# A change to a kernel

A Trainium2 kernel in raw Bass. Each change is traced through the code before it is run; then its result is given, and at the end why.

## The inputs

From the reference program:

~~~python
kernel_name = 'mk_hybrid_d1_jaxref_r8_07c625'
~~~

The reference program's inputs, by name, type and shape:

~~~text
L0_attn_a_x: float32 [16, 256, 128]
L0_attn_a_wq: float32 [128, 128]
L0_attn_a_wk: float32 [128, 128]
L0_attn_a_wv: float32 [128, 128]
L0_attn_b_w_q: float32 [16, 64, 128]
L0_attn_b_w_k: float32 [16, 64, 128]
L0_attn_b_w_v: float32 [16, 64, 128]
L0_attn_b_w_o: float32 [1024, 128]
L0_ffn_W1: float32 [8, 128, 512]
L0_ffn_b1: float32 [8, 512]
L0_ffn_W2: float32 [8, 512, 128]
L0_ffn_b2: float32 [8, 128]
L0_ffn_Wr: float32 [128, 8]
L0_ffn_br: float32 [8]
~~~

## The kernel

This version passes the check below. Parts that the changes do not touch are left out, as marked.

~~~python
from contextlib import ExitStack
import numpy as np
import concourse.bass as bass
from concourse import mybir
F32 = mybir.dt.float32
F32R = mybir.dt.float32r
BF16 = mybir.dt.bfloat16
I32 = mybir.dt.int32
ALU = mybir.AluOpType
ACT = mybir.ActivationFunctionType
AX = mybir.AxisListType
P = 128
NB, M, D = 16, 256, 128
TPB = M // P
NT = NB * TPB
H, DK = 16, 64
NPAIR = H // 2
E, F = 8, 512
FC = F // P
GROUPS = 2
GB = NB // GROUPS
GT = GB * TPB
NJ = GT + E - 1
NL = GROUPS * NJ
W1W = F + FC
W2W = FC * D + D
RING = 4
EPS = 1e-5
SCALE_A = float(1.0 / np.sqrt(np.float32(D)))
SCALE_B = float(1.0 / np.sqrt(np.float32(DK)))
MASKED, HIGHEST = -3.0e38, 3.4e38
YCHUNKS = ((0, 6), (6, 12), (12, 18), (18, NJ))
XCHUNKS = ((0, 4), (4, NJ))
C_ID, C_UP, C_ONE = 0, P, 2 * P
C_ZERO, C_MASK = 3 * P, 4 * P
C_E8 = 5 * P
C_SCAN = C_E8 + E
C_TILE = C_SCAN + E * GT
C_W = C_TILE + NJ * E
def one_pass(ap):
    return ap.bitcast(F32R)
def ds(i, n=1):
    return bass.ds(i, n)
def fixed(v):
    return isinstance(v, int)
def wait(eng, sem, value):
    if not fixed(value) or value > 0:
        eng.wait_ge(sem, value)
def turns(eng, body, first, last, n=2):
    assert first % n == 0 and last % n == 0
    with eng.Fori(first // n, last // n) as turn:
        for u in range(n):
            body(turn * n + u, u)
def peeled(body, first, last, n=2):
    for s in range(first, last):
        body(s, s % n)
def head_at(h):
    return h ^ 1
V_TURNS = {0: (0, 0), 2: (1, 0), 4: (0, 1), 9: (1, 1)}
def expert_steps(eng, step):
    second = NJ // RING * RING
    peeled(step, 0, 2 * RING, RING)
    turns(eng, step, 2 * RING, second, RING)
    peeled(step, second, second + RING, RING)
    turns(eng, step, second + RING, NL // RING * RING, RING)
    peeled(step, NL // RING * RING, NL + 5, RING)
def has(b, n=NB):
    return not fixed(b) or 0 <= b < n
def build(nc, x, wqk_a, wv_a, rope, w_q, w_k, wv_b, w_o, W1, b1t, W2, b2, Wr, br, cst, out):
    ctx = ExitStack()
    with ctx:
        def sb(name, shape, dt=F32):
            return ctx.enter_context(nc.sbuf_tensor(name, shape, dt))
        def sem(name):
            return ctx.enter_context(nc.semaphore(name))
        xs_dram = [nc.dram_tensor(f"xs_dram{g}", [P * NJ, D], F32, kind="Internal").ap() for g in range(GROUPS)]
        ys_dram = [nc.dram_tensor(f"ys_dram{g}", [P * NJ, D], F32, kind="Internal").ap() for g in range(GROUPS)]
        X = sb("X", [P, NT, D])
        CST = sb("CST", [P, C_W])
        ident = CST[:, C_ID:C_ID + P]
        upperb = sb("upperb", [P, P], BF16)
        onesb = sb("onesb", [P, P], BF16)
        half = sb("half", [P, TPB])
        WQK = sb("WQK", [P, 4, D])
        WVA = sb("WVA", [P, D])
        ROPE = sb("ROPE", [P, 2, 2 * M])
        QKh, QKl = (sb(n, [P, H, D]) for n in ("QKh", "QKl"))
        WVBh, WVBl = (sb(n, [P, H * DK]) for n in ("WVBh", "WVBl"))
        WO = sb("WO", [P, NPAIR, D])
        W1S = sb("W1S", [P, E, W1W])
        W2S = sb("W2S", [P, E, W2W])
        WRS = sb("WRS", [P, E])
        BRS = sb("BRS", [P, E])
        LN = {}
        for n in "AFB":
            LN[n] = {
                "stats": sb(f"stats{n}", [P, 2, TPB, 6]), "mv": sb(f"mv{n}", [P, 2, TPB, 2]),
                "var": sb(f"var{n}", [P, 2, TPB]), "rstd": sb(f"rstd{n}", [P, 2, TPB]),
                "out": LN["A"]["out"] if n == "B" else sb(f"ln{n}", [P, 2, TPB, D]),
                "s_stats": sem(f"ln{n}_stats"), "s_mv": sem(f"ln{n}_mv"), "s_var": sem(f"ln{n}_var"),
                "s_rstd": sem(f"ln{n}_rstd"), "s_out": sem(f"ln{n}_out"),
            }
        TOK = sb("TOK", [P, NT, D])
        XY = sb("XY", [P, NL, D])
        lent = XY[:, NJ:NL, :].rearrange("p j d -> p (j d)")
        xs1 = sb("xs1", [P, 2, D])
        w1b1 = sb("w1b1", [P, 2, W1W])
        xnT = sb("xnT", [P, 2, M])
        rot = w1b1[:, :, 0:2 * M]
        qks = lent[:, 4 * TPB * M:4 * TPB * M + 2 * M]
# ... lines 111 to 114 left out
        pTa = lent[:, 2 * TPB * M:4 * TPB * M].rearrange("p (a b m) -> p a b m", a=2, b=TPB)
        xh, xl = (sb(n, [P, 2, M]) for n in ("xh", "xl"))
        g0 = lent[:, 2 * H * DK:2 * H * DK + 2 * P].rearrange("p (a q) -> p a q", a=2)
        gh, gl = (sb(n, [P, 2, P]) for n in ("gh", "gl"))
# ... lines 119 to 121 left out
        pT1 = lent[:, 2 * H * DK + 2 * P:2 * H * DK + 4 * P].rearrange("p (a q) -> p a q", a=2)
        vh, vl = (sb(n, [P, 2, H * DK]) for n in ("vh", "vl"))
        v1 = lent[:, 0:2 * H * DK].rearrange("p (a c) -> p a c", a=2)
        yT = sb("yT", [P, 2, NPAIR, M])
        WQB = yT[0:DK, 0, :, :].rearrange("p a (c d) -> p (a c) d", c=2)
        WKB = yT[0:DK, 1, :, :].rearrange("p a (c d) -> p (a c) d", c=2)
        WVB = pb.rearrange("p a b -> p (a b)")[:, 0:H * DK]
# ... lines 129 to 132 left out
        LG = sb("LG", [P, NT, E])
        GATE = sb("GATE", [P, NT])
        POS = sb("POS", [P, NT], I32)
        TE = sb("TE", [P, NL], I32)
# ... lines 137 to 158 left out
        PS = ctx.enter_context(nc.psum_tensor("PS", [P, 8, 512], F32))
# ... lines 160 to 167 left out
        r_xT_ps, r_xT, r_tok, r_lg_ps, r_lg = (sem("r_" + n) for n in ("xT_ps", "xT", "tok", "lg_ps", "lg"))
# ... lines 169 to 177 left out
        b_comb, b_xT_ps, b_xT, b_xl, b_v_ps, b_v, b_vl, b_out_ps, b_x = (
            sem("b_" + n) for n in ("comb", "xT_ps", "xT", "xl", "v_ps", "v", "vl", "out_ps", "x"))
        b_g_ps, b_g, b_gl, b_s_ps, b_nb, b_exp, b_rinv, b_p, b_pT_ps, b_pTh, b_pT, b_av, b_y = (
            sem("b_h" + n) for n in ("g_ps", "g", "gl", "s_ps", "nb", "exp", "rinv", "p", "pT_ps", "pTh", "pT", "av", "y"))
        dve_waited, pool_waited = sem("dve_waited"), sem("pool_waited")
        x_done, s_out = sem("x_done"), sem("out_stored")
        block = ctx.enter_context(nc.Block())
        @block.sync
        def _(sp):
# ... lines 187 to 226 left out
            for q in range(8):
                sp.wait_ge(x_done, q + 1)
                sp.dma_start(ov[:, 4 * q:4 * q + 4, :], X[:, 4 * q:4 * q + 4, :]).then_inc(s_out, 16)
            sp.wait_ge(s_out, 8 * 16)
        @block.gpsimd
        def _(pool):
            nc.gpsimd.memset(XY[:, 0:NJ, :], 0.0).then_inc(s_zero, 1)
            pool.wait_ge(s_castb, 1)
            def rstd(ln, n, slot):
                pool.wait_ge(ln["s_var"], n + 1)
                nc.gpsimd.tensor_tensor(ln["rstd"][:, slot, :], ln["var"][:, slot, :], half[:, :],
                                        ALU.pow).then_inc(ln["s_rstd"], 1)
            def scatter(k, t):
                tile = GT * (k % GROUPS) + t
                nc.gpsimd.indirect_dma_start(
                    out=xs_dram[k % GROUPS], out_offset=bass.IndirectOffsetOnAxis(ap=POS[:, tile:tile + 1], axis=0),
                    in_=TOK[:, tile, :], in_offset=None).then_inc(scattered[k], 16)
            def before_scatters(k):
                pool.wait_ge(r_step, STEPS * (k + 1))
                pool.wait_ge(r_tok, GB * (k + 1))
                if k < GROUPS:
                    pool.wait_ge(s_xs0, 32)
                else:
                    for c in range(len(XCHUNKS)):
                        pool.wait_ge(xs_in[k - GROUPS][c], 16)
            def gather(k, t):
                tile = GT * (k % GROUPS) + t
                nc.gpsimd.indirect_dma_start(
                    out=TOK[:, tile, :], out_offset=None, in_=ys_dram[k % GROUPS],
                    in_offset=bass.IndirectOffsetOnAxis(ap=POS[:, tile:tile + 1], axis=0)
                ).then_inc(gathered[k] if k < 3 else last_gathered[t // 4], 16)
            def attn_a(s, u):
                if has(s):
                    rstd(LN["A"], s, u)
                if has(s - 4):
                    rstd(LN["F"], s - 4, u)
                b = s - 1
                if has(b):
                    pool.wait_ge(a_qks, b + 1)
                    wait(pool, a_rope, b)
                    if fixed(b) and b == 0:
                        pool.wait_ge(s_wa, 48)
                    nc.gpsimd.tensor_tensor(rot[:, 1, :], qks[:, :], ROPE[:, 1, :], ALU.mult).then_inc(a_sin, 1)
            peeled(attn_a, 0, 8)
            turns(pool, attn_a, 8, 14)
            for s in range(14, NB + 5):
                attn_a(s, s % 2)
                if s == 14:
# ... lines 275 to 283 left out
            def attn_b(s, u, more=None):
                hb, fb = s - 1, s - 2
                for h in range(H):
                    b, hh = (hb, h - 2) if h >= 2 else (fb, h - 2 + H)
                    if has(b):
                        pool.wait_ge(b_rinv, b * H + (hh + 1))
                        pool.sem_inc(pool_waited)
                        nc.gpsimd.tensor_scalar(pb[:, hh % 4, 0:P], pb[:, hh % 4, 0:P], rib[:, hh % 4, 0:1], 1.0,
                                                ALU.mult, ALU.mult)
                        nc.gpsimd.tensor_scalar(pb[:, hh % 4, P:3 * P], pb[:, hh % 4, P:3 * P], rib[:, hh % 4, 1:2],
                                                1.0, ALU.mult, ALU.mult).then_inc(b_p, 1)
                    if h == 11 and has(fb):
                        rstd(LN["F"], fb + NB, u)
                    if h == 6 and has(s):
                        rstd(LN["B"], s, u)
                    if more is not None:
                        more(h)
            def gather1(h):
                if h == 0:
                    pool.wait_ge(ys_out[1], 16 * len(YCHUNKS))
                gather(1, h)
            def scatter2(h):
                if h == 0:
                    before_scatters(2)
                scatter(2, h)
# ... lines 309 to 324 left out
        def _(act):
            def router_copies(n, tile, slot, bank):
                act.wait_ge(LN["F"]["s_out"], n + 1)
                nc.scalar.copy(TOK[:, ds(tile, TPB), :], LN["F"]["out"][:, slot, :, :]).then_inc(r_tok, 1)
                act.wait_ge(r_xT_ps, n + 1)
                wait(act, r_lg_ps, n - 1)
                nc.scalar.copy(fT[:, slot, :], PS[:, bank, 0:M]).then_inc(r_xT, 1)
            def attn_a(s, u):
                v = (u + 1) % 2
                b = s - 1
                if has(b):
                    act.wait_ge(a_xT_ps, b + 1)
                    wait(act, a_v_ps, b - 1)
                    nc.scalar.copy(xnT[:, v, :], PS[:, 4, 0:M]).then_inc(a_xT, 1)
                b = s - 5
                if has(b):
                    router_copies(b, TPB * b, v, 7)
                b = s - 3
                if has(b):
                    act.wait_ge(a_pT_ps, b + 1)
                    wait(act, a_out_ps, b - 1)
                    nc.scalar.copy(pTa[:, v, :, :], PS[:, 3, :].rearrange("p (t m) -> p t m", t=TPB)).then_inc(a_pT, 1)
                b = s - 1
                if has(b):
                    act.wait_ge(a_qk_ps, b + 1)
                    wait(act, a_sin, b)
                    nc.scalar.copy(qks[:, :], PS[:, 1, :]).then_inc(a_qks, 1)
                b = s - 2
                if has(b):
# ... lines 354 to 362 left out
                if has(b):
                    act.wait_ge(a_v_ps, b + 1)
                    wait(act, a_out_ps, b - 1)
                    nc.scalar.copy(va[:, v, :, :], PS[:, 5, 0:TPB * D].rearrange("p (t d) -> p t d", t=TPB)).then_inc(a_v, 1)
            def route(k):
                act.wait_ge(r_step, STEPS * k + SHIFT_STEP)
                nc.scalar.activation(r_ex[:, :, :], r_sh[:, :, :], ACT.Exp).then_inc(r_exp, 1)
            def experts(layer):
                n0 = NL * layer
                def ring(j):
                    return n0 if fixed(j) and j < 2 else n0 + (j - 1)
                def step(s, u):
                    w, v = u % 2, (u + 1) % 2
                    j = s - 2
                    if has(j, NL):
                        act.wait_ge(f_xT_ps, n0 + (j + 1))
                        wait(act, f_h_ps, ring(j))
                        nc.scalar.copy(xsT[:, w, :], PS[:, 2 + w, 0:P]).then_inc(f_xT, 1)
                    j = s - 3
                    if has(j, NL):
# ... lines 383 to 389 left out
            def attn_b(s, u):
                hb, fb, v = s - 1, s - 2, (u + 1) % 2
                for h in range(H):
                    if h % 2 == 0:
                        b, hh = (hb, h - 5) if h >= 5 else (fb, h - 5 + H)
                        if has(b):
                            pair = hh // 2
                            act.wait_ge(b_av, b * H + (hh + 1))
                            if pair == 0:
                                wait(act, b_out_ps, b - 1)
                            nc.scalar.copy(yT[:, v if b is hb else u, pair, :],
                                                  PS[:, 7, 0:M]).then_inc(b_y, 1)
                    if has(hb):
                        cnt = hb * H + h
                        act.wait_ge(b_g_ps, cnt + 1)
                        wait(act, b_s_ps, cnt - 1)
                        nc.scalar.copy(one_pass(gh[:, h % 2, :]), PS[:, 4 + h % 2, P:M])
                        nc.scalar.copy(g0[:, h % 2, :], PS[:, 4 + h % 2, 0:P]).then_inc(b_g, 1)
                        if h in V_TURNS:
                            i, c = V_TURNS[h]
                            act.wait_ge(b_v_ps, hb * 4 + (2 * c + i + 1))
                            if h == 0:
                                wait(act, b_av, (hb - 1) * H)
                            to = (one_pass(vh[:, v, :]), v1[:, v, :])[i]
                            nc.scalar.copy(to[:, c * 512:c * 512 + 512], PS[:, 6, :]).then_inc(b_v, 1)
                    b, hh = (hb, h - 3) if h >= 3 else (fb, h - 3 + H)
                    if has(b):
                        cnt = b * H + hh
                        act.wait_ge(b_pT_ps, cnt + 1)
                        wait(act, b_av, cnt - 1)
                        nc.scalar.copy(one_pass(pTh[:, hh % 2, :]), PS[:, 2 + hh % 2, 0:M]).then_inc(b_pTh, 1)
                    b, hh = (hb, h - 1) if h >= 1 else (fb, H - 1)
                    if has(b):
                        cnt = b * H + hh
                        act.wait_ge(b_nb, cnt + 1)
                        wait(act, b_pT_ps, cnt - 3)
                        wait(act, b_rinv, cnt - 3)
                        r = hh % 4
                        nc.scalar.activation(pb[:, r, 0:P], PS[:, hh % 2, 0:P], ACT.Exp, bias=nbb[:, r, 0:1],
                                             scale=-1.0, accum_out=rsb[:, r, 0:1])
                        nc.scalar.activation(pb[:, r, P:3 * P], PS[:, hh % 2, P:3 * P], ACT.Exp, bias=nbb[:, r, 1:2],
                                             scale=-1.0, accum_out=rsb[:, r, 1:2]).then_inc(b_exp, 1)
                    if h == 11 and has(s):
                        act.wait_ge(b_xT_ps, s + 1)
                        wait(act, b_s_ps, (s - 1) * H)
                        nc.scalar.copy(one_pass(xh[:, u, :]), PS[:, 6, 0:M])
                        nc.scalar.copy(xnT[:, u, :], PS[:, 6, 0:M]).then_inc(b_xT, 1)
                    if h == 13 and has(fb):
                        router_copies(fb + NB, TPB * fb, u, 6)
            peeled(attn_a, 0, 8)
            turns(act, attn_a, 8, 14)
            route(0)
            turns(act, attn_a, 14, 16)
            peeled(attn_a, 16, NB + 5)
            route(1)
            for q in range(4):
                act.wait_ge(b_qk_ps, q + 1)
                nc.scalar.copy(one_pass(QKh[:, 4 * q:4 * q + 4, :]),
                               PS[:, q, :].rearrange("p (h d) -> p h d", h=4)).then_inc(b_qk, 1)
            act.wait_ge(s_wb, 64)
            nc.scalar.copy(one_pass(WVBh[:, :]), WVB).then_inc(b_wv, 1)
            experts(0)
            peeled(attn_b, 0, 1)
# ... lines 453 to 461 left out
        def _(dve):
# ... lines 463 to 466 left out
            def bn_stats(ln, n, tile, slot):
                dve.sem_inc(dve_waited)
                for i in range(TPB):
                    last = nc.vector.bn_stats(ln["stats"][:, slot, i, :], X[:, ds(tile + i), :])
                last.then_inc(ln["s_stats"], 1)
            def bn_aggr(ln, n, slot):
                dve.wait_ge(ln["s_stats"], n + 1)
                dve.sem_inc(dve_waited)
                for i in range(TPB):
                    last = nc.vector.bn_aggr(ln["mv"][:, slot, i, :], ln["stats"][:, slot, i, :])
                last.then_inc(ln["s_mv"], 1)
            def norm_var(ln, n, slot):
                dve.wait_ge(ln["s_mv"], n + 1)
                nc.vector.tensor_scalar(ln["var"][:, slot, :], ln["mv"][:, slot, :, 1], EPS, None,
                                        ALU.add).then_inc(ln["s_var"], 1)
            def norm_stats(ln, n, tile, slot):
                bn_stats(ln, n, tile, slot)
                bn_aggr(ln, n, slot)
                norm_var(ln, n, slot)
            def norm_apply(ln, n, tile, slot):
                dve.wait_ge(ln["s_rstd"], n + 1)
                for i in range(TPB):
                    last = nc.vector.tensor_scalar(ln["out"][:, slot, i, :], X[:, ds(tile + i), :],
                                                   ln["mv"][:, slot, i, 0:1], ln["rstd"][:, slot, i:i + 1],
                                                   ALU.subtract, ALU.mult)
                last.then_inc(ln["s_out"], 1)
            def logits(n, tile, bank):
                dve.wait_ge(r_lg_ps, n + 1)
                nc.vector.tensor_tensor(LG[:, ds(tile, TPB), :],
                                        PS[:, bank, M:M + TPB * E].rearrange("p (t e) -> p t e", t=TPB),
                                        BRS[:, None, :].to_broadcast([P, TPB, E]), ALU.add).then_inc(r_lg, 1)
            def attn_a(s, u):
                v = (u + 1) % 2
# ... lines 500 to 512 left out
                if has(s):
                    if not fixed(s) or s >= 2:
                        dve.wait_ge(a_xT_ps, s - 1)
                    norm_stats(LN["A"], s, TPB * s, u)
                if has(b):
                    dve.wait_ge(a_x, b + 1)
                    wait(dve, r_tok, b - 1)
                    norm_stats(LN["F"], b, TPB * b, u)
                b = s - 3
                if has(b):
# ... lines 523 to 556 left out
            def route(k):
# ... lines 558 to 561 left out
                def then(ins):
                    done[0] += 1
                    ins.then_inc(r_step, 1)
                    dve.wait_ge(r_step, done[0])
                def over_e(ap):
                    return ap.unsqueeze(2).to_broadcast([P, GT, E])
                dve.wait_ge(r_lg, GB * (k + 1))
                then(nc.vector.reduce_max(r_mx[:, :], lg, AX.X))
                then(nc.vector.tensor_tensor(r_sh[:, :, :], lg, over_e(r_mx[:, :]), ALU.subtract))
# ... lines 571 to 615 left out
            def experts(layer):
                n0 = NL * layer
                def ring(j):
                    return n0 if fixed(j) and j < 2 else n0 + (j - 1)
                def step(s, u):
                    v, w, r = (u + 1) % 2, u % 2, u % RING
# ... lines 622 to 630 left out
                    if has(j, NL):
# ... lines 632 to 638 left out
                        nc.vector.tensor_copy(w1b1[:, w, :], W1S[:, ds(e), :])
                        wait(dve, f_y, n0 if fixed(j) and j < RING else n0 + (j - (RING - 1)))
                        nc.vector.tensor_copy(w2b2[:, (u - 2) % RING, :], W2S[:, ds(e), :]).then_inc(f_w, 1)
                    j = s
                    if has(j, NL):
                        for kk in range(GROUPS):
                            for c, (j0, _) in enumerate(XCHUNKS):
                                if fixed(j) and j == (kk * NJ if kk else j0):
                                    dve.wait_ge(xs_in[GROUPS * layer + kk][c], 16)
                        wait(dve, f_xT_ps, ring(j))
                        nc.vector.tensor_copy(xs1[:, w, :], XY[:, ds(j), :]).then_inc(f_in, 1)
                expert_steps(dve, step)
            def combine(tile, s_inc):
                for i in range(TPB):
                    last = nc.vector.scalar_tensor_tensor(
                        out=X[:, ds(tile + i), :], in0=TOK[:, ds(tile + i), :], scalar=GATE[:, ds(tile + i)],
                        in1=X[:, ds(tile + i), :], op0=ALU.mult, op1=ALU.add)
                if s_inc is not None:
                    last.then_inc(s_inc, 1)
            def attn_b(s, u):
                hb, fb, v = s - 1, s - 2, (u + 1) % 2
                for h in range(H):
                    b, hh = (hb, h - 2) if h >= 2 else (fb, h - 2 + H)
                    if has(b):
                        cnt = b * H + hh
                        dve.wait_ge(b_exp, cnt + 1)
                        wait(dve, b_p, cnt - 3)
                        nc.vector.reciprocal(rib[:, hh % 4, :], rsb[:, hh % 4, :]).then_inc(b_rinv, 1)
                    b, hh = (hb, h - 1) if h >= 1 else (fb, H - 1)
                    if has(b):
                        cnt = b * H + hh
                        dve.wait_ge(b_s_ps, cnt + 1)
                        dve.sem_inc(dve_waited)
                        for c0, c1, m in ((0, P, C_MASK), (P, 3 * P, C_ZERO)):
                            ps = PS[:, hh % 2, c0:c1]
                            last = nc.vector.tensor_tensor_reduce(
                                ps, ps, CST[:, m:m + c1 - c0], -SCALE_B, HIGHEST, ALU.add, ALU.min,
                                nbb[:, hh % 4, c0 // P:c0 // P + 1])
                        last.then_inc(b_nb, 1)
                    if has(hb):
                        dve.wait_ge(b_g, hb * H + (h + 1))
                        nc.vector.tensor_tensor(one_pass(gl[:, h % 2, :]), PS[:, 4 + h % 2, P:M], gh[:, h % 2, :],
                                                ALU.subtract).then_inc(b_gl, 1)
                    b, hh = (hb, h - 3) if h >= 3 else (fb, h - 3 + H)
                    if has(b):
                        cnt = b * H + hh
                        dve.wait_ge(b_pTh, cnt + 1)
                        nc.vector.tensor_tensor(one_pass(pTl[:, hh % 2, :]), PS[:, 2 + hh % 2, 0:M], pTh[:, hh % 2, :],
                                                ALU.subtract)
                        nc.vector.tensor_copy(pT1[:, hh % 2, :], PS[:, 2 + hh % 2, M:3 * P]).then_inc(b_pT, 1)
                    if h in (0, 4) and has(hb):
                        dve.wait_ge(b_v, hb * 4 + (h // 2 + 1))
                        c = slice(h // 4 * 512, h // 4 * 512 + 512)
                        nc.vector.tensor_tensor(one_pass(vl[:, v, c]), PS[:, 6, :], vh[:, v, c],
                                                ALU.subtract).then_inc(b_vl, 1)
                    if h == 8 and has(fb):
                        dve.wait_ge(b_out_ps, fb + 1)
                        nc.vector.tensor_tensor(X[:, ds(TPB * fb, TPB), :],
                                                PS[:, 6, 0:TPB * D].rearrange("p (t d) -> p t d", t=TPB),
                                                X[:, ds(TPB * fb, TPB), :], ALU.add).then_inc(b_x, 1)
                    if h == 9 and has(fb):
                        dve.wait_ge(b_x, fb + 1)
                        dve.wait_ge(r_tok, fb + (NB - 1))
                        bn_stats(LN["F"], fb + NB, TPB * fb, u)
                    if h == 10 and has(fb):
                        bn_aggr(LN["F"], fb + NB, u)
                    if h == 11 and has(fb):
                        norm_var(LN["F"], fb + NB, u)
                    if h == 12 and has(fb):
                        norm_apply(LN["F"], fb + NB, TPB * fb, u)
                    if h == 15 and has(fb):
                        logits(fb + NB, TPB * fb, 6)
                    if h == 3 and has(s):
                        if fixed(s) and s in (0, GB):
                            dve.wait_ge(gathered[s // GB], 16 * GT)
                        combine(TPB * s, b_comb)
                    if h == 4 and has(s):
                        dve.wait_ge(b_comb, s + 1)
                        wait(dve, b_xT_ps, s - 1)
                        bn_stats(LN["B"], s, TPB * s, u)
                    if h == 5 and has(s):
                        bn_aggr(LN["B"], s, u)
                    if h == 6 and has(s):
                        norm_var(LN["B"], s, u)
                    if h == 8 and has(s):
                        norm_apply(LN["B"], s, TPB * s, u)
                    if h == 12 and has(s):
                        dve.wait_ge(b_xT, s + 1)
                        nc.vector.tensor_tensor(one_pass(xl[:, u, :]), PS[:, 6, 0:M], xh[:, u, :],
                                                ALU.subtract).then_inc(b_xl, 1)
            peeled(attn_a, 0, 8)
            turns(dve, attn_a, 8, 14)
            route(0)
            turns(dve, attn_a, 14, 16)
            peeled(attn_a, 16, NB + 5)
            route(1)
            for q in range(4):
                dve.wait_ge(b_qk, q + 1)
                nc.vector.tensor_tensor(one_pass(QKl[:, 4 * q:4 * q + 4, :]),
                                        PS[:, q, :].rearrange("p (h d) -> p h d", h=4),
                                        QKh[:, 4 * q:4 * q + 4, :], ALU.subtract).then_inc(b_qkl, 1)
            dve.wait_ge(b_wv, 1)
            nc.vector.tensor_tensor(one_pass(WVBl[:, :]), WVB, WVBh[:, :], ALU.subtract).then_inc(b_qkl, 1)
            experts(0)
            peeled(attn_b, 0, 1)
# ... lines 744 to 753 left out
            for q in range(8):
                if q >= 4:
                    dve.wait_ge(last_gathered[q - 4], 64)
                for b in range(2):
                    combine(4 * q + TPB * b, x_done if b == 1 else None)
        @block.tensor
        def _(pe):
            mm, tr = nc.tensor.matmul, nc.tensor.transpose
            def split(ps, lhs, rhs):
                mm(ps, one_pass(lhs[0]), one_pass(rhs[0]), start=True, stop=False)
                mm(ps, one_pass(lhs[0]), one_pass(rhs[1]), start=False, stop=False)
                return mm(ps, one_pass(lhs[1]), one_pass(rhs[0]), start=False, stop=True)
            def router_T(n, slot, bank):
                pe.wait_ge(LN["F"]["s_out"], n + 1)
                for i in range(TPB):
                    last = tr(PS[:, bank, i * P:(i + 1) * P], LN["F"]["out"][:, slot, i, :], ident)
                last.then_inc(r_xT_ps, 1)
            def router(n, slot, bank):
                pe.wait_ge(r_xT, n + 1)
                for i in range(TPB):
                    last = mm(PS[:, bank, M + i * E:M + (i + 1) * E], fT[:, slot, i * P:(i + 1) * P], WRS[:, :],
                              start=True, stop=True)
                last.then_inc(r_lg_ps, 1)
            def attn_a(s, u):
                v = (u + 1) % 2
                b = s - 1
                if has(b):
                    pe.wait_ge(LN["A"]["s_out"], b + 1)
                    wait(pe, a_xT, b)
                    for i in range(TPB):
                        last = tr(PS[:, 4, i * P:(i + 1) * P], LN["A"]["out"][:, v, i, :], ident)
                    last.then_inc(a_xT_ps, 1)
                b = s - 5
                if has(b):
                    if fixed(b) and b == 0:
                        pe.wait_ge(s_wr, 32)
                    wait(pe, r_lg, b)
                    router_T(b, v, 7)
                b = s - 3
                if has(b):
                    pe.wait_ge(a_exp, b + 1)
                    wait(pe, a_pT, b)
                    for kc in range(TPB):
                        for i in range(TPB):
                            last = tr(PS[:, 3, kc * M + i * P:kc * M + (i + 1) * P],
                                      pa[:, v, i, kc * P:(kc + 1) * P], ident)
                    last.then_inc(a_pT_ps, 1)
                b = s - 1
                if has(b):
# ... lines 803 to 807 left out
                    for i in range(2):
                        for w in range(2):
                            last = mm(PS[:, i, w * M:(w + 1) * M], WQK[:, 2 * w + i, :], xnT[:, v, :],
                                      start=True, stop=True)
                    last.then_inc(a_qk_ps, 1)
# ... lines 813 to 821 left out
                if has(b):
                    wait(pe, a_v, b)
                    for i in range(TPB):
                        last = mm(PS[:, 5, i * D:(i + 1) * D], xnT[:, v, i * P:(i + 1) * P], WVA[:, :],
                                  start=True, stop=True)
                    last.then_inc(a_v_ps, 1)
# ... lines 828 to 835 left out
                                      va[:, v, kc, :], start=kc == 0, stop=kc == TPB - 1)
                    last.then_inc(a_out_ps, 1)
                b = s - 5
                if has(b):
                    router(b, v, 7)
            def route(k):
                pe.wait_ge(r_step, STEPS * k + HOT_STEP)
                bank = 7 if k < GROUPS else 6
                if k >= GROUPS:
                    pe.wait_ge(b_xl, 10 if k == 2 else NB)
                hot = r_hot[:, :, :].rearrange("p e t -> p (e t)")
                mm(PS[:, bank, 0:E * GT], upperb[:, :], hot, start=True, stop=True)
                mm(PS[:, bank, E * GT:2 * E * GT], onesb[:, :], hot, start=True, stop=True).then_inc(r_pre_ps, 1)
                pe.wait_ge(r_step, STEPS * k + READ_STEP)
            def experts(layer):
                n0 = NL * layer
                def ring(j):
                    return n0 if fixed(j) and j < 2 else n0 + (j - 1)
                def step(s, u):
                    v, w, r = (u + 1) % 2, u % 2, u % RING
                    j = s - 1
                    if has(j, NL):
                        n = n0 + j
                        pe.wait_ge(f_in, n + 1)
                        wait(pe, f_xT, ring(j))
                        tr(PS[:, 2 + v, 0:P], xs1[:, v, :], ident).then_inc(f_xT_ps, 1)
                    j = s - 3
                    if has(j, NL):
# ... lines 864 to 881 left out
            def attn_b(s, u):
                hb, fb, v = s - 1, s - 2, (u + 1) % 2
                def scores(b, hh, slot):
                    cnt = b * H + hh
                    pe.wait_ge(b_g, cnt + 1)
                    pe.wait_ge(b_gl, cnt + 1)
                    wait(pe, b_exp, cnt - 1)
                    ps = PS[:, hh % 2, :]
                    mm(ps[:, 0:P], g0[:, hh % 2, :], xnT[:, slot, 0:P], start=True, stop=True)
                    split(ps[:, P:3 * P], (gh[:, hh % 2, :], gl[:, hh % 2, :]), (xh[:, slot, :], xl[:, slot, :])
                          ).then_inc(b_s_ps, 1)
                def transposes(b, hh):
                    cnt = b * H + hh
                    pe.wait_ge(b_p, cnt + 1)
                    wait(pe, b_pT, cnt - 1)
                    for c in range(3):
                        last = tr(PS[:, 2 + hh % 2, c * P:(c + 1) * P], pb[:, hh % 4, c * P:(c + 1) * P], ident)
                    last.then_inc(b_pT_ps, 1)
                def product(b, hh, slot):
                    cnt = b * H + hh
                    pe.wait_ge(b_pT, cnt + 1)
                    if hh in (0, H // 2):
                        pe.wait_ge(b_v, b * 4 + (2 if hh == 0 else 4))
                        pe.wait_ge(b_vl, b * 2 + (1 if hh == 0 else 2))
                    if hh % 2 == 0:
                        wait(pe, b_y, b * NPAIR + hh // 2)
                    head = head_at(hh)
                    q = DK * (head % 2)
                    c = slice((head - 1) * DK if q else head * DK, (head + 1) * DK)
                    split(PS[0:q + DK, 7, 0:M], (vh[:, slot, c], vl[:, slot, c]), (pTh[:, hh % 2, :], pTl[:, hh % 2, :]))
                    c = slice(head * DK, (head + 1) * DK)
                    last = mm(PS[q:q + DK, 7, P:M], v1[:, slot, c], pT1[:, hh % 2, :],
                              start=False, stop=True, skip_group_check=True)
                    last.then_inc(b_av, 1)
                for h in range(H):
                    if has(hb):
                        cnt = hb * H + h
                        if h == 0:
                            pe.wait_ge(b_xT, hb + 1)
                            pe.wait_ge(b_xl, hb + 1)
                        wait(pe, b_g, cnt - 1)
                        wait(pe, b_gl, cnt - 1)
                        split(PS[:, 4 + h % 2, 0:M], (QKh[:, head_at(h), :], QKl[:, head_at(h), :]), (xh[:, v, :], xl[:, v, :])
                              ).then_inc(b_g_ps, 1)
                        if h in V_TURNS:
                            i, c = V_TURNS[h]
                            if h == 0 and has(s - 3):
                                pe.wait_ge(r_lg, s + (NB - 2))
                            if h > 0:
                                pe.wait_ge(b_v, hb * 4 + (2 * c + i))
                                pe.wait_ge(b_vl, hb * 2 + (1 if h < 9 else 2))
                            if h == 9 and has(fb):
                                pe.wait_ge(b_x, fb + 1)
                            split(PS[:, 6, :], [x_[:, v, i * P:(i + 1) * P] for x_ in (xh, xl)],
                                  [w_[:, c * 512:(c + 1) * 512] for w_ in (WVBh, WVBl)]).then_inc(b_v_ps, 1)
                    if h >= 1 and has(hb):
                        scores(hb, h - 1, v)
                    if h == 0 and has(fb):
                        scores(fb, H - 1, u)
                    if h >= 3 and has(hb):
                        transposes(hb, h - 3)
                    if h < 3 and has(fb):
                        transposes(fb, h - 3 + H)
                    if h >= 4 and has(hb):
                        product(hb, h - 4, v)
                    if h < 4 and has(fb):
                        product(fb, h - 4 + H, u)
                    if h in (6, 7) and has(fb):
                        i = h - 6
                        if i == 0:
                            pe.wait_ge(b_y, fb * NPAIR + NPAIR)
                            if has(hb):
                                pe.wait_ge(b_v, hb * 4 + 3)
                                pe.wait_ge(b_vl, hb * 2 + 2)
                        for pair in range(NPAIR):
                            last = mm(PS[:, 6, i * D:(i + 1) * D], yT[:, u, pair, i * P:(i + 1) * P], WO[:, pair, :],
                                      start=pair == 0, stop=pair == NPAIR - 1)
                        if i == 1:
                            last.then_inc(b_out_ps, 1)
                    if h == 11 and has(s):
                        pe.wait_ge(LN["B"]["s_out"], s + 1)
                        if has(hb):
                            pe.wait_ge(b_v, hb * 4 + 4)
                        for i in range(TPB):
                            last = tr(PS[:, 6, i * P:(i + 1) * P], LN["B"]["out"][:, u, i, :], ident)
                        last.then_inc(b_xT_ps, 1)
                    if h == 13 and has(fb):
                        if has(s):
                            pe.wait_ge(b_xl, s + 1)
                        router_T(fb + NB, u, 6)
                    if h == 14 and has(fb):
                        router(fb + NB, u, 6)
            pe.wait_ge(s_cst, 16)
            pe.wait_ge(s_castb, 1)
            peeled(attn_a, 0, 8)
            turns(pe, attn_a, 8, 14)
            route(0)
            turns(pe, attn_a, 14, 16)
            peeled(attn_a, 16, NB + 5)
            route(1)
            pe.wait_ge(s_wb, 64)
# ... lines 983 to 997 left out
STEPS, SHIFT_STEP, HOT_STEP, READ_STEP = 28, 2, 6, 9
_OUT = (NB, M, D)
# ... lines 1000 to 1018 left out
def kernel(**inputs):
# ... lines 1020 to 1044 left out
    args = [nc.dram_tensor(n, v.shape, mybir.dt.from_np(v.dtype), kind="ExternalInput").ap()
            for n, v in arrays.items()]
    out = nc.dram_tensor("out_dram", _OUT, F32, kind="ExternalOutput").ap()
# ... lines 1048 to 1051 left out
~~~

## The check

Each version is built for the chip and then run in the instruction-level simulator with its race detector on. The run must end, and the outputs must be finite and agree with the reference within bounds. A version can fail by a data race, a semaphore race, a deadlock, NaN or inf, wrong values, a read of memory that it has not written, or a refusal by the build. The simulator fills memory that was never written with NaN and refuses most reads of bytes that still belong to an earlier tile.

## Change 1, to the kernel above

~~~diff
--- before.py
+++ after.py
@@ -56,7 +56,7 @@
         body(s, s % n)
 def head_at(h):
     return h ^ 1
-V_TURNS = {0: (0, 0), 2: (1, 0), 4: (0, 1), 9: (1, 1)}
+VT, VW = 8, M
 def expert_steps(eng, step):
     second = NJ // RING * RING
     peeled(step, 0, 2 * RING, RING)
@@ -292,7 +292,7 @@
                                                 ALU.mult, ALU.mult)
                         nc.gpsimd.tensor_scalar(pb[:, hh % 4, P:3 * P], pb[:, hh % 4, P:3 * P], rib[:, hh % 4, 1:2],
                                                 1.0, ALU.mult, ALU.mult).then_inc(b_p, 1)
-                    if h == 11 and has(fb):
+                    if h == 12 and has(fb):
                         rstd(LN["F"], fb + NB, u)
                     if h == 6 and has(s):
                         rstd(LN["B"], s, u)
@@ -405,13 +405,18 @@
                         wait(act, b_s_ps, cnt - 1)
                         nc.scalar.copy(one_pass(gh[:, h % 2, :]), PS[:, 4 + h % 2, P:M])
                         nc.scalar.copy(g0[:, h % 2, :], PS[:, 4 + h % 2, 0:P]).then_inc(b_g, 1)
-                        if h in V_TURNS:
-                            i, c = V_TURNS[h]
-                            act.wait_ge(b_v_ps, hb * 4 + (2 * c + i + 1))
+                        if h < VT:
+                            act.wait_ge(b_v_ps, hb * VT + (h + 1))
                             if h == 0:
                                 wait(act, b_av, (hb - 1) * H)
-                            to = (one_pass(vh[:, v, :]), v1[:, v, :])[i]
-                            nc.scalar.copy(to[:, c * 512:c * 512 + 512], PS[:, 6, :]).then_inc(b_v, 1)
+                            to = (one_pass(vh[:, v, :]), v1[:, v, :])[h % 2]
+                            nc.scalar.copy(to[:, h // 2 * VW:(h // 2 + 1) * VW], PS[:, 4 + h % 2, M:2 * M]
+                                           ).then_inc(b_v, 1)
+                    if h == 12 and has(s):
+                        act.wait_ge(b_xT_ps, s + 1)
+                        wait(act, b_s_ps, (s - 1) * H)
+                        nc.scalar.copy(one_pass(xh[:, u, :]), PS[:, 4, M:2 * M])
+                        nc.scalar.copy(xnT[:, u, :], PS[:, 4, M:2 * M]).then_inc(b_xT, 1)
                     b, hh = (hb, h - 3) if h >= 3 else (fb, h - 3 + H)
                     if has(b):
                         cnt = b * H + hh
@@ -429,12 +434,7 @@
                                              scale=-1.0, accum_out=rsb[:, r, 0:1])
                         nc.scalar.activation(pb[:, r, P:3 * P], PS[:, hh % 2, P:3 * P], ACT.Exp, bias=nbb[:, r, 1:2],
                                              scale=-1.0, accum_out=rsb[:, r, 1:2]).then_inc(b_exp, 1)
-                    if h == 11 and has(s):
-                        act.wait_ge(b_xT_ps, s + 1)
-                        wait(act, b_s_ps, (s - 1) * H)
-                        nc.scalar.copy(one_pass(xh[:, u, :]), PS[:, 6, 0:M])
-                        nc.scalar.copy(xnT[:, u, :], PS[:, 6, 0:M]).then_inc(b_xT, 1)
-                    if h == 13 and has(fb):
+                    if h == 14 and has(fb):
                         router_copies(fb + NB, TPB * fb, u, 6)
             peeled(attn_a, 0, 8)
             turns(act, attn_a, 8, 14)
@@ -677,6 +677,10 @@
                         last.then_inc(b_nb, 1)
                     if has(hb):
                         dve.wait_ge(b_g, hb * H + (h + 1))
+                        if h < VT:
+                            dve.wait_ge(b_v, hb * VT + (h + 1))
+                        if h == 12 and has(s):
+                            dve.wait_ge(b_xT, s + 1)
                         nc.vector.tensor_tensor(one_pass(gl[:, h % 2, :]), PS[:, 4 + h % 2, P:M], gh[:, h % 2, :],
                                                 ALU.subtract).then_inc(b_gl, 1)
                     b, hh = (hb, h - 3) if h >= 3 else (fb, h - 3 + H)
@@ -686,25 +690,25 @@
                         nc.vector.tensor_tensor(one_pass(pTl[:, hh % 2, :]), PS[:, 2 + hh % 2, 0:M], pTh[:, hh % 2, :],
                                                 ALU.subtract)
                         nc.vector.tensor_copy(pT1[:, hh % 2, :], PS[:, 2 + hh % 2, M:3 * P]).then_inc(b_pT, 1)
-                    if h in (0, 4) and has(hb):
-                        dve.wait_ge(b_v, hb * 4 + (h // 2 + 1))
-                        c = slice(h // 4 * 512, h // 4 * 512 + 512)
-                        nc.vector.tensor_tensor(one_pass(vl[:, v, c]), PS[:, 6, :], vh[:, v, c],
+                    if h < VT and h % 2 == 0 and has(hb):
+                        dve.wait_ge(b_v, hb * VT + (h + 1))
+                        c = slice(h // 2 * VW, (h // 2 + 1) * VW)
+                        nc.vector.tensor_tensor(one_pass(vl[:, v, c]), PS[:, 4, M:2 * M], vh[:, v, c],
                                                 ALU.subtract).then_inc(b_vl, 1)
-                    if h == 8 and has(fb):
+                    if h == 9 and has(fb):
                         dve.wait_ge(b_out_ps, fb + 1)
                         nc.vector.tensor_tensor(X[:, ds(TPB * fb, TPB), :],
                                                 PS[:, 6, 0:TPB * D].rearrange("p (t d) -> p t d", t=TPB),
                                                 X[:, ds(TPB * fb, TPB), :], ALU.add).then_inc(b_x, 1)
-                    if h == 9 and has(fb):
+                    if h == 10 and has(fb):
                         dve.wait_ge(b_x, fb + 1)
                         dve.wait_ge(r_tok, fb + (NB - 1))
                         bn_stats(LN["F"], fb + NB, TPB * fb, u)
-                    if h == 10 and has(fb):
+                    if h == 11 and has(fb):
                         bn_aggr(LN["F"], fb + NB, u)
-                    if h == 11 and has(fb):
+                    if h == 12 and has(fb):
                         norm_var(LN["F"], fb + NB, u)
-                    if h == 12 and has(fb):
+                    if h == 13 and has(fb):
                         norm_apply(LN["F"], fb + NB, TPB * fb, u)
                     if h == 15 and has(fb):
                         logits(fb + NB, TPB * fb, 6)
@@ -724,7 +728,7 @@
                         norm_apply(LN["B"], s, TPB * s, u)
                     if h == 12 and has(s):
                         dve.wait_ge(b_xT, s + 1)
-                        nc.vector.tensor_tensor(one_pass(xl[:, u, :]), PS[:, 6, 0:M], xh[:, u, :],
+                        nc.vector.tensor_tensor(one_pass(xl[:, u, :]), PS[:, 4, M:2 * M], xh[:, u, :],
                                                 ALU.subtract).then_inc(b_xl, 1)
             peeled(attn_a, 0, 8)
             turns(dve, attn_a, 8, 14)
@@ -842,7 +846,7 @@
                 pe.wait_ge(r_step, STEPS * k + HOT_STEP)
                 bank = 7 if k < GROUPS else 6
                 if k >= GROUPS:
-                    pe.wait_ge(b_xl, 10 if k == 2 else NB)
+                    pe.wait_ge(r_lg, GB * (k + 1))
                 hot = r_hot[:, :, :].rearrange("p e t -> p (e t)")
                 mm(PS[:, bank, 0:E * GT], upperb[:, :], hot, start=True, stop=True)
                 mm(PS[:, bank, E * GT:2 * E * GT], onesb[:, :], hot, start=True, stop=True).then_inc(r_pre_ps, 1)
@@ -900,9 +904,9 @@
                 def product(b, hh, slot):
                     cnt = b * H + hh
                     pe.wait_ge(b_pT, cnt + 1)
-                    if hh in (0, H // 2):
-                        pe.wait_ge(b_v, b * 4 + (2 if hh == 0 else 4))
-                        pe.wait_ge(b_vl, b * 2 + (1 if hh == 0 else 2))
+                    if hh % 4 == 0:
+                        pe.wait_ge(b_v, b * VT + (hh // 2 + 2))
+                        pe.wait_ge(b_vl, b * (VT // 2) + (hh // 4 + 1))
                     if hh % 2 == 0:
                         wait(pe, b_y, b * NPAIR + hh // 2)
                     head = head_at(hh)
@@ -921,19 +925,25 @@
                             pe.wait_ge(b_xl, hb + 1)
                         wait(pe, b_g, cnt - 1)
                         wait(pe, b_gl, cnt - 1)
-                        split(PS[:, 4 + h % 2, 0:M], (QKh[:, head_at(h), :], QKl[:, head_at(h), :]), (xh[:, v, :], xl[:, v, :])
-                              ).then_inc(b_g_ps, 1)
-                        if h in V_TURNS:
-                            i, c = V_TURNS[h]
-                            if h == 0 and has(s - 3):
-                                pe.wait_ge(r_lg, s + (NB - 2))
-                            if h > 0:
-                                pe.wait_ge(b_v, hb * 4 + (2 * c + i))
-                                pe.wait_ge(b_vl, hb * 2 + (1 if h < 9 else 2))
-                            if h == 9 and has(fb):
-                                pe.wait_ge(b_x, fb + 1)
-                            split(PS[:, 6, :], [x_[:, v, i * P:(i + 1) * P] for x_ in (xh, xl)],
-                                  [w_[:, c * 512:(c + 1) * 512] for w_ in (WVBh, WVBl)]).then_inc(b_v_ps, 1)
+                        if 2 <= h < VT + 2:
+                            pe.wait_ge(b_v, hb * VT + (h - 1))
+                            if h % 2 == 0:
+                                pe.wait_ge(b_vl, hb * (VT // 2) + h // 2)
+                        if h == 14 and has(s):
+                            pe.wait_ge(b_xT, s + 1)
+                            pe.wait_ge(b_xl, s + 1)
+                        if h < VT:
+                            i, c = h % 2, slice(h // 2 * VW, (h // 2 + 1) * VW)
+                            split(PS[:, 4 + i, M:2 * M], [x_[:, v, i * P:(i + 1) * P] for x_ in (xh, xl)],
+                                  [w_[:, c] for w_ in (WVBh, WVBl)]).then_inc(b_v_ps, 1)
+                    if h == 12 and has(s):
+                        pe.wait_ge(LN["B"]["s_out"], s + 1)
+                        for i in range(TPB):
+                            last = tr(PS[:, 4, M + i * P:M + (i + 1) * P], LN["B"]["out"][:, u, i, :], ident)
+                        last.then_inc(b_xT_ps, 1)
+                    if has(hb):
+                        split(PS[:, 4 + h % 2, 0:M], (QKh[:, head_at(h), :], QKl[:, head_at(h), :]),
+                              (xh[:, v, :], xl[:, v, :])).then_inc(b_g_ps, 1)
                     if h >= 1 and has(hb):
                         scores(hb, h - 1, v)
                     if h == 0 and has(fb):
@@ -946,30 +956,21 @@
                         product(hb, h - 4, v)
                     if h < 4 and has(fb):
                         product(fb, h - 4 + H, u)
-                    if h in (6, 7) and has(fb):
-                        i = h - 6
-                        if i == 0:
+                    if 5 <= h < 9 and has(fb):
+                        i = (h - 5) // 2
+                        if h == 5:
                             pe.wait_ge(b_y, fb * NPAIR + NPAIR)
-                            if has(hb):
-                                pe.wait_ge(b_v, hb * 4 + 3)
-                                pe.wait_ge(b_vl, hb * 2 + 2)
-                        for pair in range(NPAIR):
+                            if has(s - 3):
+                                pe.wait_ge(r_lg, s + (NB - 2))
+                        for k in range(NPAIR // 2):
+                            pair = (h - 5) % 2 * (NPAIR // 2) + k
                             last = mm(PS[:, 6, i * D:(i + 1) * D], yT[:, u, pair, i * P:(i + 1) * P], WO[:, pair, :],
                                       start=pair == 0, stop=pair == NPAIR - 1)
-                        if i == 1:
+                        if h == 8:
                             last.then_inc(b_out_ps, 1)
-                    if h == 11 and has(s):
-                        pe.wait_ge(LN["B"]["s_out"], s + 1)
-                        if has(hb):
-                            pe.wait_ge(b_v, hb * 4 + 4)
-                        for i in range(TPB):
-                            last = tr(PS[:, 6, i * P:(i + 1) * P], LN["B"]["out"][:, u, i, :], ident)
-                        last.then_inc(b_xT_ps, 1)
-                    if h == 13 and has(fb):
-                        if has(s):
-                            pe.wait_ge(b_xl, s + 1)
+                    if h == 14 and has(fb):
                         router_T(fb + NB, u, 6)
-                    if h == 14 and has(fb):
+                    if h == 15 and has(fb):
                         router(fb + NB, u, 6)
             pe.wait_ge(s_cst, 16)
             pe.wait_ge(s_castb, 1)
~~~

### Trace

1. Hunks in order.
- `V_TURNS` becomes `VT, VW = 8, M`: eight V pieces of 256 columns.
- Pool: `rstd(LN["F"])` moves from h 11 to 12.
- ACT: the V copy runs at h<8 from `PS[:, 4 + h % 2, M:2 * M]`, with `b_v_ps` and `b_v` counting 8 per batch. The xh/xnT copies move to h 12 and read `PS[:, 4, M:2 * M]`.
- ACT: the old copy block goes; `router_copies` moves to h 14.
- DVE: the gl subtract gains waits on `b_v` and `b_xT`.
- DVE: vl at even h<8 from bank 4 (`b_vl` 4 per batch); the F chain moves one h later.
- DVE: xl reads bank 4.
- PE route: the `b_xl` wait becomes `r_lg`.
- PE product: new `b_v` and `b_vl` counts.
- PE: V and xT go to the upper halves of banks 4/5, issued before g.
- PE: the out projection spreads over h 5..8; `router_T` at 14, `router` at 15.

2. Shapes and values. M:2M is columns 256:512, inside one 512-column bank. Piece h holds token tile h%2 and columns (h//2)*256 onward; h=7 gives 768:1024, the end of `H * DK`. Even h goes to vh, odd h to v1. Product hh=0 reads head 1, slice 0:128; hh=3 reads head 2; hh=12..15 read 768:1024. Its waits are `b_v` ≥ 8b+2, +4, +6, +8 and `b_vl` ≥ 4b+1..4b+4 at hh=0, 4, 8, 12, which cover the pieces exactly. Does a `start=True` break an open group? The Trainium skill (PSUM — Partial Sum Buffer) says the first matmul clears bits over the bank but leaves the data. The V group finishes before the g group starts. In bank 6, tile 0's group runs over h 5, 6 and tile 1's over h 7, 8, with no other bank-6 matmul between them. No sum is cut.

3. Banks 4/5, PE against ACT. The same page warns that two engines on one bank collide even at disjoint columns, so each pair is checked per bank. At h<8 ACT first waits `b_g_ps` ≥ cnt+1. The g split is issued after the V split, and the Trainium skill (TensorE: Matmul & The Clock Gate) states that matmuls end in program order. So both PE writes are complete before ACT reads. PE returns to the bank at h+2 after `b_g` and `b_gl` ≥ cnt+1, and `b_v` ≥ 8hb+h+1, which is the copy from h (h=7: PE at 9 waits 8hb+8). Closed by those waits.

4. Banks 4/5, DVE. The gl read at h waits `b_g` and `b_v` ≥ 8hb+h+1, so ACT has left the bank. The vl read at h=0, 2, 4, 6 is released to PE at h+2 by `b_vl` ≥ 4hb+1..4. The gl write follows `b_g_ps`, hence scores of h-2, in PE order.

5. h=12, bank 4. PE waits `b_g`, `b_gl` ≥ cnt-1 (h=10 readers), transposes, then writes g. For s≥1 ACT's xh copy follows its own wait on `b_g_ps` ≥ cnt+1, so g is complete. DVE's gl waits `b_xT` ≥ s+1, and xl waits the same. PE at h=14 waits `b_xT` and `b_xl` ≥ s+1. At s=0 `has(hb)` is false, so no g is written; at s=1, h=0, PE waits `b_xT` and `b_xl` ≥ 1. At s=16 no transpose runs. The first bank-4 write at s=0 follows `s_out` of B, set by a DVE op queued after DVE's expert steps; the expert bank use is left out, and the finding does not rest on it.

6. Reuse of xh, xl, xnT slot u at step s, h=12. The last readers are scores(fb, 15) at h=0 of step s. The transposes come later on PE, and ACT waits `b_xT_ps`. The vh write at h=0 follows products of batch hb-2 from the previous step by PE order through `b_v_ps`. Both reuses are ordered.

7. F chain, step s. DVE h12 `norm_var` feeds pool h12 `rstd`, which feeds DVE h13 `norm_apply`. PE h14 `router_T`, ACT h14 copies and PE h15 `router` follow. Pool h12 first waits `b_rinv` for head 10, issued at DVE h12 ahead of `norm_var`. No cycle so far.

8. Cycle at h=15? DVE h15 `logits` waits `r_lg_ps` from `router`, the last PE item of h15. Before it PE h15 runs:
- g, needing `b_g`/`b_gl` of h13;
- scores(14), needing `b_gl` of DVE h14 and `b_exp` of head 12;
- transposes(12), needing `b_p` from pool h14, which needs the DVE h14 reciprocal;
- product(11), needing `b_pT` from DVE h14.
`router` needs `r_xT` from ACT h14, whose earlier exp(13) needs `b_nb` from DVE h14. DVE h15's earlier items need PE h15's g, scores and transposes, all ahead of `router`. Nothing depends on `logits`.

9. Cycle at h=12..14? ACT h12's g copy needs PE past the `s_out` wait, met at DVE h8. DVE h12 gl waits `b_xT`, issued by ACT before its pTh and exp, which need only earlier DVE items. DVE h12 xl comes before h13, so PE h14 is released. At DVE h9 the `b_out_ps` increment comes from PE h8, whose needs lie at DVE h≤7. At PE h5 `b_y` ≥ 8fb+8 comes from ACT h4 (hh=15, pair 7).

10. Bank 6. Order within a step: out matmuls h5..8, DVE add h9, `router_T` h14, ACT copy, `router` h15, `logits`. The `b_xl` wait inside the `router_T` block is gone. Is the add finished? `router_T` waits F `s_out`, which descends from `bn_stats` behind `dve.wait_ge(b_x, fb + 1)`. `router` waits `r_xT`. At the next step's h5, `r_lg` ≥ s+14 equals n+1 for n=(s-3)+16: s=3 gives 17, s=17 gives 31. At s=2 no logits are pending, and bank 6's prior users precede by PE and DVE chains in partly unprinted code.

11. Route in bank 6 (k=2, 3). The call sites are left out. `r_lg` ≥ 24 or 32 repeats DVE's own `dve.wait_ge(r_lg, GB * (k + 1))`, which precedes HOT_STEP, so it adds no cycle. The value 24 is reached at s=9, h15. The old `b_xl` ≥ 10 also belongs to s=9, consistent with a route after step 9. Logits is then the last bank-6 reader, and PE ends route on `READ_STEP`.

12. Weighing. No fault was found in the printed lines; no memory grows, and every semaphore count was rescaled on both sides. The riskiest new access is ACT and DVE reading bank 4 at h=12 beside the g write. It is closed by `act.wait_ge(b_g_ps, cnt + 1)`, `dve.wait_ge(b_xT, s + 1)` and PE's h=14 waits. Residual risk is a race in the unprinted route placement. The forecast is a pass.

Verdict before the run: it passes the check (chance of passing: 77 in 100).

### Result

The version passed the check.

## Why change 1 passed

A near version failed with a data race:

~~~text
PsumBankConflict: PSUM bank conflict (core 0): DVE READ(PS) and the earlier Activation READ(PS) both use PSUM bank 4, partitions 0-31, and nothing orders them: the earlier instruction is Activation instruction #370 and engine DVE is only synchronized with Activation instructions through #369.
Prior Instruction I-2065 : ACT TensorCopy wait:S[b_v_ps]>=1 out=[dt.float32r@vh_set:[[2048, 128], [1, 256]]] in=[dt.float32@PS_set+2304:[[4096, 128], [1, 256]]]  update:S[b_v]++1
[cut]
~~~

From that version to this one:

~~~diff
--- before.py
+++ after.py
@@ -413,4 +413,9 @@
                             nc.scalar.copy(to[:, h // 2 * VW:(h // 2 + 1) * VW], PS[:, 4 + h % 2, M:2 * M]
                                            ).then_inc(b_v, 1)
+                    if h == 12 and has(s):
+                        act.wait_ge(b_xT_ps, s + 1)
+                        wait(act, b_s_ps, (s - 1) * H)
+                        nc.scalar.copy(one_pass(xh[:, u, :]), PS[:, 4, M:2 * M])
+                        nc.scalar.copy(xnT[:, u, :], PS[:, 4, M:2 * M]).then_inc(b_xT, 1)
                     b, hh = (hb, h - 3) if h >= 3 else (fb, h - 3 + H)
                     if has(b):
@@ -430,9 +435,4 @@
                         nc.scalar.activation(pb[:, r, P:3 * P], PS[:, hh % 2, P:3 * P], ACT.Exp, bias=nbb[:, r, 1:2],
                                              scale=-1.0, accum_out=rsb[:, r, 1:2]).then_inc(b_exp, 1)
-                    if h == 12 and has(s):
-                        act.wait_ge(b_xT_ps, s + 1)
-                        wait(act, b_s_ps, (s - 1) * H)
-                        nc.scalar.copy(one_pass(xh[:, u, :]), PS[:, 4, M:2 * M])
-                        nc.scalar.copy(xnT[:, u, :], PS[:, 4, M:2 * M]).then_inc(b_xT, 1)
                     if h == 14 and has(fb):
                         router_copies(fb + NB, TPB * fb, u, 6)
@@ -678,4 +678,8 @@
                     if has(hb):
                         dve.wait_ge(b_g, hb * H + (h + 1))
+                        if h < VT:
+                            dve.wait_ge(b_v, hb * VT + (h + 1))
+                        if h == 12 and has(s):
+                            dve.wait_ge(b_xT, s + 1)
                         nc.vector.tensor_tensor(one_pass(gl[:, h % 2, :]), PS[:, 4 + h % 2, P:M], gh[:, h % 2, :],
                                                 ALU.subtract).then_inc(b_gl, 1)
~~~

The rule comes from the Trainium skill (PSUM — Partial Sum Buffer): two engines on one bank and quadrant collide, reads against reads and disjoint columns included. The message applies the same rule.

The change moves the V pieces into `PS[:, 4 + h % 2, M:2 * M]`, the bank that also holds g. ScalarE raises `b_g` on the `g0` copy and then reads the bank again for V. So `dve.wait_ge(b_g, hb * H + (h + 1))` no longer means that ScalarE has left the bank. In the original kernel V sat in bank 6, and that wait was enough.

The line `dve.wait_ge(b_v, hb * VT + (h + 1))` holds the `gl` subtract until the V copy ends. The near version lacked it. Its message names I-2065, the copy into `vh` behind `b_v_ps>=1`, reading offset 2304 = 4·512 + 256: bank 4, h=0, first batch. VectorE was synchronized through #369 only; the ScalarE instruction just before the V copy is the `g0` copy, which raises `b_g`. The VectorE read is cut from the message. The code leaves only the `gl` subtract on `PS[:, 4 + h % 2, P:M]`: the other bank-4 read at h=0, the `vl` subtract, waits on `b_v`, which I-2065 itself raises. The diff also adds the `b_xT` wait at h=12 and moves the xh/xnT copies; the message shown says nothing of those lines.

On a chip the skill page gives `PSUM_COLLISION` and mostly wrong reads for such an overlap (not run).

The trace in hindsight. Step 4 decided it: it set the `gl` read against ScalarE's V copy and closed the pair with the `b_v` wait, after step 3 stated the per-bank rule. The counts in steps 2 to 11 recount correctly.

Step 8's "Nothing depends on `logits`" is false as worded. `pe.wait_ge(r_lg, s + (NB - 2))` at h=5 and the route wait depend on it. Both come after `router`, so no cycle forms.

Step 12 ranked h=12 riskiest; the near version lacked the h=12 wait as well, but its reported conflict is at h=0. Steps 10 and 11 rested on left-out lines (bank 6 at s=2, route call sites). The pass settles those for the simulator only.

To carry over. When a change packs a second result into unused columns of a PSUM bank, list every engine's reads of that bank. Check that each other engine is ordered behind the last such read by a wait that covers it (its own, or one passed on through another engine), not only behind an earlier copy.
